# A change to a kernel

A Trainium2 kernel in raw Bass. Each change is traced through the code before it is run; then its result is given, and at the end why.

## The inputs

From the reference program:

~~~python
kernel_name = 'mk_prb_d1_jaxref_r4_9e46e3'
_drawn_inputs = setup_inputs
def setup_inputs(seed: int=0):
    np.random.seed(seed)
    _w = jnp.asarray
    def _L0_attn_setup():
        import jax, jax.numpy as jnp
        import numpy as np
        B, T, D, H = (2, 512, 256, 16)
        key = jax.random.key(seed)
        k0, k1, k2, k3 = jax.random.split(key, 4)
        s = 0.02
        return {'x': jax.random.normal(k0, (B, T, D), dtype=jnp.float32), 'Wqkv': jax.random.normal(k1, (3 * D, D), dtype=jnp.float32) * s, 'Wout': jax.random.normal(k2, (D, D), dtype=jnp.float32) * s, 'bout': jax.random.normal(k3, (D,), dtype=jnp.float32) * s}
    _L0_attn_in = _L0_attn_setup()
    def _L0_ffn_setup():
        import jax, jax.numpy as jnp
        import numpy as np
        BLOCK = 16
        _GRID = jnp.array([0.0, 0.5, 1.0, 1.5, 2.0, 3.0, 4.0, 6.0], dtype=jnp.float32)
        _MID = jnp.array([0.25, 0.75, 1.25, 1.75, 2.5, 3.5, 5.0], dtype=jnp.float32)
        def fp4_quant_dequant(x):
            shape = x.shape
            xb = x.reshape(shape[:-1] + (shape[-1] // BLOCK, BLOCK))
            scale = jnp.max(jnp.abs(xb), axis=-1, keepdims=True) / 6.0
            scale = jnp.maximum(scale, jnp.float32(1e-12))
            xn = xb / scale
            idx = jnp.searchsorted(_MID, jnp.abs(xn))
            q = _GRID[idx] * jnp.sign(xn) * scale
            return q.reshape(shape)
        def fp4_linear(x, w):
            xq = fp4_quant_dequant(x)
            wq = fp4_quant_dequant(w)
            return jnp.einsum('bsk,nk->bsn', xq, wq)
        key = jax.random.key(seed)
        k1, k2, k3, k4 = jax.random.split(key, 4)
        H, I = (256, 704)
        x = jax.random.normal(k1, (4, 1024, H), dtype=jnp.float32)
        w_gate = jax.random.normal(k2, (I, H), dtype=jnp.float32) * 0.02
        w_up = jax.random.normal(k3, (I, H), dtype=jnp.float32) * 0.02
        w_down = jax.random.normal(k4, (H, I), dtype=jnp.float32) * 0.02
        return {'x': x, 'w_gate': w_gate, 'w_up': w_up, 'w_down': w_down}
    _L0_ffn_in = _L0_ffn_setup()
    _d = {'L0_attn_x': _L0_attn_in['x'], 'L0_attn_Wqkv': _L0_attn_in['Wqkv'], 'L0_attn_Wout': _L0_attn_in['Wout'], 'L0_attn_bout': _L0_attn_in['bout'], 'L0_ffn_w_gate': _L0_ffn_in['w_gate'], 'L0_ffn_w_up': _L0_ffn_in['w_up'], 'L0_ffn_w_down': _L0_ffn_in['w_down']}
    _x0 = _d['L0_attn_x']
    _d['L0_attn_x'] = jax.random.normal(jax.random.fold_in(jax.random.key(seed), 1), (4, 2048, 256), dtype=_x0.dtype)
    del _x0
    return _d
def setup_inputs(seed=0):
    import zlib
    import numpy as np
    out = dict(_drawn_inputs(seed))
    spreads = {}
    factors = {'L0_attn_Wqkv': 8.0,
     'L0_attn_Wout': 8.0,
     'L0_attn_bout': 62.08,
     'L0_ffn_w_gate': 8.0,
     'L0_ffn_w_up': 8.0,
     'L0_ffn_w_down': 8.0}
    for name, (base, spread) in spreads.items():
        noise = np.random.default_rng([zlib.crc32(name.encode()), seed]).standard_normal(out[name].shape)
        drawn = base * np.exp(spread * noise) if base else spread * noise
        out[name] = jnp.asarray(drawn.astype(out[name].dtype))
    for name, factor in factors.items():
        out[name] = (out[name] * factor).astype(out[name].dtype)
    return out
~~~

## The kernel

This version passes the check below. Parts that the changes do not touch are left out, as marked.

~~~python
import struct
from contextlib import ExitStack
import concourse.bass as bass
from concourse import mybir
F32 = mybir.dt.float32
F32R = mybir.dt.float32r
BF16 = mybir.dt.bfloat16
F16 = mybir.dt.float16
I32 = mybir.dt.int32
ALU = mybir.AluOpType
ACT = mybir.ActivationFunctionType
AX_X = mybir.AxisListType.X
P = 128
B, T, D = 4, 2048, 256
H = 16
DH = D // H
I = 704
NTOK = B * T
KD = D // P
# ... lines 20 to 29 left out
HG = 4
NHG = H // HG
SLOT = 32
QC = 512
NQC = T // QC
NKB = T // P
PARTS = 2
SHIFT_PARTS = 2
ROWS = P // 2
STACK_AT = DH
UNIT = 2.0 ** 15
# ... lines 41 to 43 left out
GRP = 512
GT = GRP // P
ICH = I // 2
NCB = ICH // QBLK
PRIMED = 1
def prime(nc, semaphores):
    block = nc.Block()
# ... lines 51 to 72 left out
    def __init__(self, eng, sem, base, total):
        self.eng, self.sem, self.base, self.total, self.n = eng, sem, base, total, 0
# ... lines 75 to 90 left out
class GatedWeights:
    def __init__(self, nc, ctx, once, wts):
        def sb(name, shape, dt=F32):
            return ctx.enter_context(nc.sbuf_tensor(name, shape, dt))
# ... lines 95 to 100 left out
        self.cleared, self.ld = once("w_cleared"), [once(f"w_ld{k}") for k in range(3)]
# ... lines 102 to 111 left out
        for pair in range(ITILES // 2):
# ... lines 113 to 115 left out
    def clear(self, pool):
        pool.memset(self.w[0][:, 5 * D:], 0.0).then_inc(self.cleared, 1)
        pool.memset(self.w[1][:, 5 * D:], 0.0).then_inc(self.cleared, 1)
        pool.memset(self.w[2][:, :], 0.0).then_inc(self.cleared, 1)
    def load(self, sp, sources):
        full = (I // P) * P
        for k in range(2):
            sp.wait_ge(self.cleared, k + 1)
            sp.dma_start(self.w[k][:, 0:5 * D].rearrange("p (o k) -> p o k", k=D),
                         sources[k][0:full, :].rearrange("(o p) k -> p o k", p=P)).then_inc(self.ld[k], 16)
            sp.dma_start(self.w[k][0:I - full, 5 * D:], sources[k][full:I, :]).then_inc(self.ld[k], 16)
        sp.wait_ge(self.cleared, 3)
        sp.dma_start(self.w[2][:, :].rearrange("p (o n) -> p o n", o=KD)[:, :, 0:I],
                     sources[2].rearrange("(o p) n -> p o n", p=P)).then_inc(self.ld[2], 16)
# ... lines 130 to 164 left out
    def fill(self, pe, f, bank, banks, ident):
        k, sources, _, _ = self.fills[f]
        pe.wait_ge(self.quantised, k + 1)
        if f >= banks:
            pe.wait_ge(self.lo_made, f - banks + 1)
        for n, src in enumerate(sources):
            last = pe.transpose(bank[:, n * P:(n + 1) * P], src, ident[:, :])
        last.then_inc(self.filled, 1)
    def high(self, act, f, bank):
        _, _, hi, _ = self.fills[f]
        act.wait_ge(self.filled, f + 1)
        act.activation(hi, as_filled(bank, hi), ACT.Copy).then_inc(self.hi_made, 1)
    def low(self, dve, f, bank):
# ... lines 178 to 184 stand in the diff
        qkv_in = sb("qkv_in", [P, 3 * KD, D])
        out_in = sb("out_in", [P, KD, D])
        ones, spread = sb("w_ones", [P, P]), sb("w_spread", [P, 2, P])
        qk_amax, qk_floor, qk_scale = sb("w_qk_amax", [P, 2]), sb("w_qk_floor", [P, 2]), sb("w_qk_scale", [P, 2])
        banks = [ctx.enter_context(nc.psum_tensor(f"w_bank{i}", [P, 512], F32)) for i in range(4)]
        amax_bank = ctx.enter_context(nc.psum_tensor("w_amax_bank", [P, 512], F32))
# ... lines 191 to 197 left out
        block = ctx.enter_context(nc.Block())
        @block.gpsimd
        def _(pool):
            pool.memset(ident[:, :], 0.0).then_inc(identity_made, 1)
            pool.memset(ones[:, :], 1.0).then_inc(ones_made, 1)
            pool.wait_ge(identity_made, 1)
# ... lines 204 to 209 stand in the diff
            for o in range(KD):
                for hg in range(NHG):
# ... lines 212 to 235 left out
        def _(dve):
# ... lines 237 to 262 left out
            for f, (_, hi, lo, _, _) in enumerate(fills):
                if lo is not None:
                    dve.wait_ge(hi_made, f + 1)
# ... lines 266 to 272 stand in the diff
        def sb(name, shape, dt=F32):
            return ctx.enter_context(nc.sbuf_tensor(name, shape, dt))
        def two(name, shape, dt=F32):
            return [sb(f"{name}{p}", shape, dt) for p in range(2)]
        def sems(name):
            return [sem(f"{name}{p}") for p in range(2)]
# ... lines 279 to 282 left out
        var_eps = two("a_var_eps", [P, GT])
        xt_hi = two("a_xt_hi", [P, KD, GRP], F32R)
        xt_lo = two("a_xt_lo", [P, KD, GRP], F32R)
# ... lines 286 to 291 stand in the diff
        spare = [XT[:, kk, :] for kk in range(KD)] + [QK[:, o, :] for o in range(4)]
        consts = once("a_consts")
        x_ld, var_ready, rstd_ready, xn_ready, norm_st = (
            [once(f"a_x_ld{p}") for p in range(2)], sems("a_var_ready"), sems("a_rstd_ready"), sems("a_xn_ready"), sems("a_norm_st"))
        xt_ps, xt_hi_done, xt_lo_done = sems("a_xt_ps"), sems("a_xt_hi_done"), sems("a_xt_lo_done")
        qk_ps = [sems(f"a_qk_ps{h}_") for h in range(2)]
# ... lines 298 to 303 stand in the diff
        def over_groups(body):
            for g in range(groups):
                body(g // 2, g % 2, lambda k: g + k < groups)
        def later(r, p, k):
            return r + (p + k) // 2, (p + k) % 2
        prime(nc, primed)
        block = ctx.enter_context(nc.Block())
        @block.gpsimd
        def _(pool):
# ... lines 313 to 316 left out
            def make_rstd(r, p):
                pool.wait_ge(var_ready[p], r + 1 + PRIMED)
                pool.tensor_tensor(mean_rstd[p][:, :, 1], var_eps[p][:, :], minus_half[:, :], ALU.pow).then_inc(rstd_ready[p], 1)
            pool.memset(minus_half[:, :], -0.5).then_inc(consts, 1)
            pool.wait_ge(consts, 1)
            load_x(0, 0)
            load_x(0, 1)
# ... lines 324 to 340 stand in the diff
                ch = Chain(dve, dve_own, (r * 2 + p) * own + PRIMED, own)
                dve.wait_ge(x_ld[p], r * 16 + 16)
                for k in range(GT):
                    ins = dve.bn_stats(stats[p][:, k, :], x_in[p][:, k, :])
# ... lines 345 to 396 left out
        def _(pe):
            def turn(r, p):
# ... lines 399 to 401 left out
                for kk in range(KD):
                    for k in range(GT):
                        ins = pe.transpose(XT[:, kk, k * P:(k + 1) * P], xn[p][:, k, kk * P:(kk + 1) * P], ident[:, :])
                ins.then_inc(xt_ps[p], 1)
            turn(0, 0)
            def body(r, p, ahead):
                before = later(r, p, -1)
# ... lines 409 to 414 stand in the diff
                        for n, (w, m, kk) in enumerate(terms):
                            ins = pe.matmul(QK[:, o, :], w[:, kk, o * P:(o + 1) * P], m[:, kk, :],
                                            start=n == 0, stop=n == len(terms) - 1)
                    ins.then_inc(qk_ps[h][p], 1)
# ... lines 419 to 427 left out
                ins.then_inc(v_ps[p], 1)
            over_groups(body)
            last = later(0, 0, groups - 1)
# ... lines 431 to 436 stand in the diff
            def turned_high(r, p):
                act.wait_ge(xt_ps[p], r + 1 + PRIMED)
                act.activation(xt_hi[p][:, :, :], XT[:, :, :], ACT.Copy).then_inc(xt_hi_done[p], 1)
            act.wait_ge(consts, 1)
            turned_high(0, 0)
            def body(r, p, ahead):
                act.wait_ge(parts_st[p], r * (16 * 2 * PARTS) + PRIMED)
                for h in range(2):
                    s = slice(2 * h, 2 * h + 2)
                    act.wait_ge(qk_ps[h][p], r + 1 + PRIMED)
# ... lines 447 to 452 stand in the diff
            over_groups(body)
            for f in range(len(gated_w.fills)):
                gated_w.high(act, f, spare[f % len(spare)])
        @block.sync
        def _(sp):
            def store_norm(r, p):
# ... lines 459 to 464 stand in the diff
                g = r * 2 + p
                tokens = bass.ds(g * GRP, GRP)
                for k, done in enumerate((part0_done, part1_done)):
                    for h, name in enumerate(("q", "k")):
# ... lines 469 to 471 left out
                        sp.dma_start(dram[name][k, :, tokens].rearrange("(o p) t -> p o t", p=P),
                                     part[k][p][:, s, :]).then_inc(parts_st[p], 16)
                    if k == 1 and ahead(2):
                        store_norm(*later(r, p, 2))
# ... lines 476 to 487 stand in the diff
    for at, k in enumerate(order):
        eng.dma_start(dst[at * DH:(at + 1) * DH, :, :],
                      src[k, bass.ds(h * DH, heads * DH), tokens].rearrange("(h d) t -> d h t", d=DH)).then_inc(sem, 16)
def load_pairs(eng, dst, src, order, hg, tokens, sem):
    for e in range(2):
        for n, k in enumerate(order):
            at = e * ROWS + STACK_AT + n * DH
            eng.dma_start(dst[at:at + DH, :, :],
# ... lines 496 to 518 stand in the diff
            return ctx.enter_context(nc.sbuf_tensor(name, shape, dt))
        self.row_turned, self.minus_max = sb("m_row_turned", [P, P]), sb("m_minus_max", [P, P])
        self.minus_unit = sb("m_minus_unit", [P, 1])
        self.part = [sb(f"m_part{k}", [P, P], F16) for k in range(SHIFT_PARTS)]
        self.turned, self.negated = once("m_turned"), once("m_negated")
        self.part0, self.part1, self.st = once("m_part0"), once("m_part1"), once("m_st")
        self.primed = [self.turned, self.negated, self.part0, self.part1]
        self.dmas = SHIFT_PARTS * (P // SLOT)
# ... lines 527 to 534 left out
    def store(self, pool, n, dram):
        pool.wait_ge(self.part1, n + 1 + PRIMED)
        for k in range(SHIFT_PARTS):
            rows = dram["shift"][k, bass.ds(n * MAX_HEADS, MAX_HEADS), :].rearrange("h (i t) -> (h i) t", t=P)
            for a in range(P // SLOT):
                at = slice(a * SLOT, (a + 1) * SLOT)
                pool.dma_start(rows[:, at].rearrange("(c r) s -> r c s", r=SLOT),
                               self.part[k][at, :].rearrange("r (c s) -> r c s", s=SLOT)).then_inc(self.st, 16)
    def stored(self, eng, n):
        eng.wait_ge(self.st, 16 * self.dmas * (n + 1))
class Ahead:
    def __init__(self, nc, ctx, once, dram, x_rows, bout, last_shift):
        self.dram, self.x_rows, self.bout, self.last_shift = dram, x_rows, bout, last_shift
        self.primed = []
        def sem(name):
            self.primed.append(once(name))
            return self.primed[-1]
        def sems(name):
            return [sem(f"{name}{p}") for p in range(2)]
        def sb(name, shape, dt=F32):
            return ctx.enter_context(nc.sbuf_tensor(name, shape, dt))
        def two(name, shape, dt=F32):
            return [sb(f"{name}{p}", shape, dt) for p in range(2)]
        self.q_st, self.k_st = two("q_st", [P, HG // 2, QC], F16), two("k_st", [P, HG // 2, T], F16)
        self.quarter, self.future = sb("quarter", [P, SLOT], BF16), sb("future", [P, P], BF16)
        self.v_in, self.v_sb = sb("v_in", [P, NKB, D]), two("v_sb", [P, NKB, HG * SLOT])
        self.x_in, self.bias, self.norm = sb("x_in", [P, XRING, D]), sb("bias", [P, D]), sb("norm", [P, ALL, 2])
        self.consts, self.q_zeroed, self.bias_ld, self.norm_ld = once("consts"), once("q_zeroed"), once("bias_ld"), once("norm_ld")
        self.v_slots, self.k_units = once("v_slots"), [once(f"k_units{p}") for p in range(2)]
        self.group_ld, self.q_ld, self.v_ld, self.v_ready = sems("group_ld"), sems("q_ld"), sem("v_ld"), sem("v_ready")
# ... lines 565 to 614 left out
    def load_first(self, sp):
        sp.dma_start(self.norm[:, :, :], self.dram["norm"]).then_inc(self.norm_ld, 16)
        sp.dma_start(self.bias[:, :], self.bout.rearrange("(a n) -> a n", a=1).to_broadcast([P, D])).then_inc(self.bias_ld, 16)
        self.load_keys(sp, 0)
        sp.wait_ge(self.q_zeroed, 4)
        self.load_queries(sp, 0)
# ... lines 621 to 786 stand in the diff
        self.group = b * NHG + hg
        self.chunk = self.group * NQC + c
        self.diagonal = j >= c * (QC // P)
        self.skip = max(0, j * P - c * QC)
        self.width = QC - self.skip
        self.first, self.last = j == 0, (j + 1) * P == (c + 1) * QC
        self.early, self.late = [], []
TILES = T // P
ALL = B * TILES
MARKS = 40
STEP_COST = -85
# ... lines 798 to 808 left out
    ends, total = [], 0
# ... lines 810 to 812 left out
    at = 0
# ... lines 814 to 823 left out
DOWN_AT = (38, 4)
# ... lines 825 to 834 left out
def projected_at(t, side):
    g = t - PROJ_FROM
# ... lines 837 to 843 stand in the diff
    fb = D // QBLK
    hb = I // QBLK
    inside = sum(projected_at(t, side) is not None for t in range(ALL) for side in range(2))
    primed = []
    sem = loop_sems(primed)
    with ExitStack() as ctx:
        def sb(name, shape, dt=F32):
            return ctx.enter_context(nc.sbuf_tensor(name, shape, dt))
        def two(name, shape, dt=F32):
            return [sb(f"{name}{p}", shape, dt) for p in range(2)]
        def ps(name, shape):
            return ctx.enter_context(nc.psum_tensor(name, shape, F32))
        def sems(name):
            return [sem(f"{name}{p}") for p in range(2)]
        q_st, k_st, quarter, future, v_in, v_sb = ahead.q_st, ahead.k_st, ahead.quarter, ahead.future, ahead.v_in, ahead.v_sb
        probs = [[sb(f"probs{h}_{n}", [P, 2, QC]) for n in range(PROBS)] for h in range(2)]
        o_turned = two("o_turned", [P, QC])
# ... lines 861 to 872 stand in the diff
        xt_hi, xt_lo = sb("xt_hi", [P, KD * P], F32R), sb("xt_lo", [P, KD * P], F32R)
        gate_sb, below = two("gate_sb", [P, ICH]), two("below", [P, ICH])
# ... lines 875 to 879 left out
        consts, bias_ld, norm_ld = ahead.consts, ahead.bias_ld, ahead.norm_ld
        group_ld, q_ld, v_ld, v_ready, x_ld = ahead.group_ld, ahead.q_ld, ahead.v_ld, ahead.v_ready, ahead.x_ld
        scored, exped = sems("scored"), sems("exped")
# ... lines 883 to 892 left out
        dve_own, aside = sem("dve_own"), once("aside")
# ... lines 894 to 899 left out
        block = ctx.enter_context(nc.Block())
# ... lines 901 to 906 left out
            def store(m, tiles):
                sp.wait_ge(y_final, m + tiles + PRIMED)
                b, at = divmod(m, TILES)
                sp.dma_start(out_rows[bass.ds(m * P, tiles * P), :].rearrange("(k p) d -> p k d", p=P),
                             y[:, at:at + tiles, :]).then_inc(y_st, 16)
# ... lines 912 to 1316 left out
def bass_attention_beside_fp4_gated_layer(nc, x, Wqkv, Wout, bout, w_gate, w_up, w_down, out):
    x_rows = x.rearrange("b t d -> (b t) d")
    out_rows = out.rearrange("b t d -> (b t) d")
    dram = {
# ... lines 1321 to 1326 stand in the diff
    with ExitStack() as ctx:
        def sem(name):
            return ctx.enter_context(nc.semaphore(name))
        def loop_sems(primed):
# ... lines 1331 to 1334 left out
        def sb(name, shape, dt=F32):
            return ctx.enter_context(nc.sbuf_tensor(name, shape, dt))
        ident, exp_scale = sb("ident", [P, P]), sb("exp_scale", [P, 1])
        wts = {"out": sb("w_out", [P, NHG // 2, D])}
        for half in ("hi", "lo"):
# ... lines 1340 to 1355 stand in the diff
    import numpy as _np
    import concourse.bacc as _bacc
# ... lines 1358 to 1361 left out
    for name in _INS:
        a = _np.ascontiguousarray(inputs[name])
        arrays[f"in_{name}_dram"] = a
        args.append(nc.dram_tensor(f"in_{name}_dram", a.shape, _mybir.dt.from_np(a.dtype), kind="ExternalInput").ap())
    for i, (shape, dtype) in enumerate(_OUTS):
        dt = _mybir.dt.from_np(_np.dtype(dtype))
        args.append(nc.dram_tensor(f"out_{i}_dram", shape, dt, kind="ExternalOutput").ap())
# ... lines 1369 to 1372 left out
~~~

## The check

Each version is built for the chip and then run in the instruction-level simulator with its race detector on. The run must end, and the outputs must be finite and agree with the reference within bounds. A version can fail by a data race, a semaphore race, a deadlock, NaN or inf, wrong values, a read of memory that it has not written, or a refusal by the build. The simulator fills memory that was never written with NaN and refuses most reads of bytes that still belong to an earlier tile.

## Change 1, to the kernel above

~~~diff
--- before.py
+++ after.py
@@ -178,7 +178,7 @@
         _, _, hi, lo = self.fills[f]
         dve.wait_ge(self.hi_made, f + 1)
         dve.tensor_tensor(lo, as_filled(bank, hi), hi.bitcast(F32), ALU.subtract).then_inc(self.lo_made, 1)
-def weights_phase(nc, sem, wts, gated_w, ident, exp_scale, Wqkv, Wout, sources):
+def weights_phase(nc, sem, wts, gated_w, stacks, ident, exp_scale, Wqkv, Wout, sources):
     with ExitStack() as ctx:
         def sb(name, shape, dt=F32):
             return ctx.enter_context(nc.sbuf_tensor(name, shape, dt))
@@ -204,6 +204,8 @@
             pool.affine_select(out=ident[:, :], in_=ident[:, :], compare_op=ALU.not_equal, fill=1.0, base=0,
                                pattern=[[-1, P]], channel_multiplier=1).then_inc(identity_made, 1)
             gated_w.clear(pool)
+            pool.wait_ge(gated_w.cleared, 3)
+            stacks.clear(pool, 0)
         @block.sync
         def _(sp):
             sp.dma_start(qkv_in[:, :, :], Wqkv.rearrange("(o p) k -> p o k", p=P)).then_inc(qkv_ld, 16)
@@ -266,7 +268,8 @@
                     dve.tensor_tensor(lo, as_filled(banks[f][:, :], hi), hi.bitcast(F32), ALU.subtract)
             ch.close()
 SCALES_IN, STEPS_IN, ADD_IN, TAKE_IN = (0, 1, 5), (2, 6, 9), (3, 7, 10), (4, 8, 11)
-def projection_phase(nc, once, loop_sems, wts, gated_w, ident, x_rows, dram):
+FIRST_LOADS_IN = (7, 9)
+def projection_phase(nc, once, loop_sems, wts, gated_w, ident, x_rows, dram, stacks):
     primed = []
     sem = loop_sems(primed)
     with ExitStack() as ctx:
@@ -286,6 +289,8 @@
         part = [two(f"a_part{k}_", [P, 4, GRP], F16) for k in range(PARTS)]
         v_out = two("a_v", [P, GT, D])
         minus_half = sb("a_minus_half", [P, GT])
+        k_whole, k_diff = two("a_k", [P, 2, GRP]), sb("a_k_diff", [P, 2, GRP // 2])
+        diff_part = [two(f"a_k_diff_part{k}_", [P, 2, GRP // 2], F16) for k in range(PARTS)]
         XT = ctx.enter_context(nc.psum_tensor("a_XT", [P, KD, GRP], F32))
         QK = ctx.enter_context(nc.psum_tensor("a_QK", [P, 4, GRP], F32))
         V = ctx.enter_context(nc.psum_tensor("a_V", [P, GT, D], F32))
@@ -298,6 +303,8 @@
         part0_done = [sems(f"a_part0_done{h}_") for h in range(2)]
         part1_done = [sems(f"a_part1_done{h}_") for h in range(2)]
         parts_st, v_ps, v_done, v_st = sems("a_parts_st"), sems("a_v_ps"), sems("a_v_done"), sems("a_v_st")
+        k_copied, k_differenced, diff_st = sems("a_k_copied"), sems("a_k_differenced"), sems("a_diff_st")
+        diff_part0, diff_part1 = sems("a_diff_part0_"), sems("a_diff_part1_")
         dve_own, aside = sem("a_dve_own"), once("a_aside")
         own = 2
         groups = NTOK // GRP
@@ -324,17 +331,37 @@
             make_rstd(0, 0)
             make_rstd(0, 1)
             load_x(1, 0)
+            for p in range(2):
+                pool.wait_ge(rstd_ready[p], 1 + PRIMED)
+            stacks.clear(pool, 1)
+            stacks.masks(pool, ident)
+            def key_differences(r, p):
+                blocks = k_whole[p][:, :, :].rearrange("p o (n e k) -> p (o n) e k", e=2, k=PAIR)
+                before = later(r, p, -1)
+                pool.wait_ge(k_copied[p], r + 1 + PRIMED)
+                pool.wait_ge(diff_part1[before[1]], before[0] + 1 + PRIMED)
+                pool.tensor_tensor(k_diff[:, :, :].rearrange("p o (n k) -> p (o n) k", k=PAIR), blocks[:, :, 1, :],
+                                   blocks[:, :, 0, :], ALU.subtract).then_inc(k_differenced[p], 1)
+                pool.wait_ge(k_differenced[p], r + 1 + PRIMED)
+                pool.wait_ge(diff_st[p], r * (16 * PARTS) + PRIMED)
+                pool.tensor_copy(diff_part[0][p][:, :, :], k_diff[:, :, :]).then_inc(diff_part0[p], 1)
+                pool.wait_ge(diff_part0[p], r + 1 + PRIMED)
+                pool.tensor_tensor(diff_part[1][p][:, :, :], k_diff[:, :, :], diff_part[0][p][:, :, :], ALU.subtract) \
+                    .then_inc(diff_part1[p], 1)
             def body(r, p, ahead):
                 if ahead(2):
                     make_rstd(*later(r, p, 2))
                 if ahead(3):
                     load_x(*later(r, p, 3))
                 g = 2 * r + p
+                if g:
+                    key_differences(*later(r, p, -1))
                 if g in TAKE_IN:
                     gated_w.rescale(pool, TAKE_IN.index(g))
                 if g in SCALES_IN:
                     gated_w.normalise(pool, SCALES_IN.index(g))
             over_groups(body)
+            key_differences(*later(0, 0, groups - 1))
         @block.vector
         def _(dve):
             def statistics(r, p):
@@ -409,6 +436,8 @@
                 pe.wait_ge(xt_lo_done[p], r + 1 + PRIMED)
                 for h in range(2):
                     pe.wait_ge(part1_done[h][before[1]], before[0] + 1 + PRIMED)
+                    if h == 1:
+                        pe.wait_ge(k_copied[before[1]], before[0] + 1 + PRIMED)
                     for o in (2 * h, 2 * h + 1):
                         terms = [(w, m, kk) for kk in range(KD) for w, m in
                                  ((wts["qkv_hi"], xt_hi[p]), (wts["qkv_hi"], xt_lo[p]), (wts["qkv_lo"], xt_hi[p]))]
@@ -431,6 +460,8 @@
             for f in range(len(gated_w.fills)):
                 if f in (KD, KD + 2):
                     pe.wait_ge(part1_done[(f - KD) // 2][last[1]], last[0] + 1 + PRIMED)
+                if f == KD + 2:
+                    pe.wait_ge(k_copied[last[1]], last[0] + 1 + PRIMED)
                 gated_w.fill(pe, f, spare[f % len(spare)], len(spare), ident)
         @block.scalar
         def _(act):
@@ -447,6 +478,8 @@
                     act.activation(part[0][p][:, s, :], QK[:, s, :], ACT.Copy).then_inc(part0_done[h][p], 1)
                 if ahead(1):
                     turned_high(*later(r, p, 1))
+                act.wait_ge(k_differenced[p], r + PRIMED)
+                act.activation(k_whole[p][:, :, :], QK[:, 2:4, :], ACT.Copy).then_inc(k_copied[p], 1)
                 act.wait_ge(v_ps[p], r + 1 + PRIMED)
                 act.wait_ge(v_st[p], r * 16 + PRIMED)
                 act.activation(v_out[p][:, :, :], V[:, :, :], ACT.Copy).then_inc(v_done[p], 1)
@@ -459,6 +492,11 @@
                 sp.wait_ge(consts, 1)
                 sp.wait_ge(rstd_ready[p], r + 1 + PRIMED)
                 sp.dma_start(dram["norm"][:, bass.ds((r * 2 + p) * GT, GT), :], mean_rstd[p][:, :, :]).then_inc(norm_st[p], 16)
+            def store_differences(r, p):
+                for k, done in enumerate((diff_part0, diff_part1)):
+                    sp.wait_ge(done[p], r + 1 + PRIMED)
+                    sp.dma_start(dram["kd"][k, :, bass.ds((r * 2 + p) * GRP // 2, GRP // 2)].rearrange("(o p) t -> p o t", p=P),
+                                 diff_part[k][p][:, :, :]).then_inc(diff_st[p], 16)
             store_norm(0, 0)
             store_norm(0, 1)
             def body(r, p, ahead):
@@ -476,12 +514,21 @@
                 sp.wait_ge(consts, 1)
                 sp.wait_ge(v_done[p], r + 1 + PRIMED)
                 sp.dma_start(dram["v"][:, bass.ds(g * GT, GT), :], v_out[p][:, :, :]).then_inc(v_st[p], 16)
+                if g:
+                    store_differences(*later(r, p, -1))
+                if g in FIRST_LOADS_IN:
+                    for half in range(2):
+                        sp.wait_ge(parts_st[half], T // GRP // 2 * (16 * 2 * PARTS) + PRIMED)
+                        sp.wait_ge(diff_st[half], T // GRP // 2 * (16 * PARTS) + PRIMED)
+                    stacks.load(sp, 0, FIRST_LOADS_IN.index(g), dram)
             over_groups(body)
+            store_differences(*later(0, 0, groups - 1))
             for p in range(2):
                 rounds = groups // 2
                 sp.wait_ge(norm_st[p], 16 * rounds + PRIMED)
                 sp.wait_ge(parts_st[p], 16 * 2 * PARTS * rounds + PRIMED)
                 sp.wait_ge(v_st[p], 16 * rounds + PRIMED)
+                sp.wait_ge(diff_st[p], 16 * PARTS * rounds + PRIMED)
 Q_STACK, K_STACK = (0, 1, 0), (0, 0, 1)
 STACK_DMAS = 2 * len(Q_STACK)
 def load_stack(eng, dst, src, order, h, heads, tokens, sem):
@@ -496,23 +543,67 @@
                           src[k, hg * HG * DH:(hg + 1) * HG * DH, tokens].rearrange("(p e d) t -> e d p t", e=2, d=DH)[e]) \
                 .then_inc(sem, 16)
 PAIR = P // 2
-MAX_Q, MAX_K = Q_STACK, K_STACK
-MAX_ROWS = 3 * DH
-MAX_SECOND = P // 2
 MAX_LOAD = 2
-MAX_KEYS = 1024
-MAX_BUFS = 4
-MAX_EXCESS = 8
-MAX_LEAD = 2
+MAX_COLS = T // 2
+MAX_HALF = MAX_COLS // 2
+MAX_EXCESS = 6
+MAX_LEAD = 1
 MAX_HEADS = 8
+class MaxUnit:
+    def __init__(self, block, buf, at):
+        self.block, self.buf, self.at = block, buf, at
+        self.cols = (block + 1) * PAIR
+        self.banks = [(buf, b) for b in range(at // MAX_HALF, (at + self.cols - 1) // MAX_HALF + 1)]
+        self.cuts = [(c, min(self.cols, c + MAX_HALF)) for c in range(0, self.cols, MAX_HALF)]
 def max_units():
     units = []
-    for i in range(NKB):
-        for k0 in range(0, (i + 1) * P, MAX_KEYS):
-            units.append((i, k0, min(MAX_KEYS, (i + 1) * P - k0), k0 > 0))
-    units.sort(key=lambda unit: -unit[2])
-    half = len(units) // 2
-    return [unit for pair in zip(units[:half], units[:half - 1:-1]) for unit in pair]
+    wide = [(i, NKB + NKB // 2 - 1 - i) for i in range(NKB - 1, NKB - NKB // 4 - 1, -1)]
+    narrow = [(i, NKB // 2 - 1 - i) for i in range(NKB // 2 - 1, NKB // 4 - 1, -1)]
+    for n, pair in enumerate(wide):
+        units += [MaxUnit(i, buf, 0) for buf, i in enumerate(pair)]
+        if n % 2 == 0:
+            units += [MaxUnit(i, buf, at) for buf in range(2) for at, i in zip((0, MAX_HALF), narrow[n + buf])]
+    return units
+class MaxStacks:
+    def __init__(self, once, shared):
+        self.shared = shared
+        self.q, self.k = ([tile[:, p * T:(p + 1) * T].bitcast(F16).rearrange("p (h t) -> p h t", h=MAX_LOAD) for p in range(2)]
+                          for tile in shared)
+        self.cleared, self.ld = once("m_cleared"), [once(f"m_stack_ld{p}") for p in range(2)]
+        self.dmas = 2 * (len(Q_STACK) + len(K_STACK))
+    def allocate(self, nc, ctx, once):
+        self.masked, self.future = (ctx.enter_context(nc.sbuf_tensor("m_masked", [P, P], BF16)),
+                                    ctx.enter_context(nc.sbuf_tensor("m_future", [P, PAIR], BF16)))
+        self.consts = once("m_consts")
+    def clear(self, pool, which):
+        for e in range(2):
+            if which or e:
+                pool.wait_ge(self.cleared, 2 * which + e)
+            pool.memset(self.shared[which][e * ROWS + SLOT:(e + 1) * ROWS, :], 0.0).then_inc(self.cleared, 1)
+    def masks(self, pool, ident):
+        pool.wait_ge(self.cleared, 4)
+        pool.memset(self.future[:, :], 0.0).then_inc(self.consts, 1)
+        pool.tensor_copy(self.masked[:, :], ident[:, :]).then_inc(self.consts, 1)
+        pool.wait_ge(self.consts, 2)
+        for e in range(2):
+            rows = slice(e * PAIR, (e + 1) * PAIR)
+            pool.affine_select(out=self.future[rows, :], in_=self.future[rows, :], compare_op=ALU.is_ge, fill=-1e30, base=0,
+                               pattern=[[-1, PAIR]], channel_multiplier=1).then_inc(self.consts, 1)
+        pool.affine_select(out=self.masked[PAIR:P, 0:PAIR], in_=self.masked[PAIR:P, 0:PAIR], compare_op=ALU.is_ge, fill=1.0,
+                           base=PAIR - 2, pattern=[[0, PAIR]], channel_multiplier=-1).then_inc(self.consts, 1)
+        pool.affine_select(out=self.masked[PAIR:P, PAIR:P], in_=self.masked[PAIR:P, PAIR:P], compare_op=ALU.is_ge, fill=0.0,
+                           base=PAIR - 2, pattern=[[0, PAIR]], channel_multiplier=-1).then_inc(self.consts, 1)
+        pool.wait_ge(self.consts, 6)
+        pool.affine_select(out=self.future[PAIR:P, :], in_=self.future[PAIR:P, :], compare_op=ALU.is_ge, fill=-1e30, base=PAIR - 2,
+                           pattern=[[0, PAIR]], channel_multiplier=-1).then_inc(self.consts, 1)
+        pool.wait_ge(self.consts, 7)
+    def load(self, sp, b, load, dram):
+        p, head = load % 2, load * MAX_LOAD
+        sp.wait_ge(self.cleared, 4)
+        load_stack(sp, self.q[p], dram["q"], Q_STACK, head, MAX_LOAD, bass.ds(b * T, T), self.ld[p])
+        load_stack(sp, self.k[p], dram["k"], K_STACK, head, MAX_LOAD, bass.ds(b * T, T), self.ld[p])
+        load_stack(sp, self.q[p][ROWS:P, :, :], dram["q"], Q_STACK, head, MAX_LOAD, bass.ds(b * T, T), self.ld[p])
+        load_stack(sp, self.k[p][ROWS:P, :, 0:T // 2], dram["kd"], K_STACK, head, MAX_LOAD, bass.ds(b * T // 2, T // 2), self.ld[p])
 class LastShift:
     def __init__(self, nc, ctx, once):
         def sb(name, shape, dt=F32):
@@ -621,166 +712,126 @@
         self.load_values(sp, 0)
         self.load_tile(sp, 0)
         self.load_tile(sp, 1)
-def shift_phase(nc, once, loop_sems, ident, dram, ahead, last_shift):
+def shift_phase(nc, once, loop_sems, dram, ahead, last_shift, stacks, ident):
     units = max_units()
-    assert len(units) % MAX_EXCESS == 0 and MAX_HEADS * NKB == P
-    split = MAX_KEYS // P
+    assert sorted(unit.block for unit in units) == list(range(NKB)) and MAX_HEADS * NKB == P
     primed = []
     sem = loop_sems(primed)
     with ExitStack() as ctx:
         def sb(name, shape, dt=F32):
             return ctx.enter_context(nc.sbuf_tensor(name, shape, dt))
-        def two(name, shape, dt=F32):
-            return [sb(f"{name}{p}", shape, dt) for p in range(2)]
-        def sems(name, n=2):
-            return [sem(f"{name}{p}") for p in range(n)]
-        q_diff, q_st, k_st = (two("m_q_diff", [P, MAX_LOAD, T], F16), two("m_q", [P, MAX_LOAD, T], F16),
-                              two("m_k", [P, MAX_LOAD, T], F16))
-        excess = [sb(f"m_excess{u}", [P, MAX_KEYS // 2]) for u in range(MAX_EXCESS)]
-        row_max, second_max = sb("m_row_max", [P, MAX_HEADS, NKB]), sb("m_second_max", [P, MAX_HEADS, NKB - split])
+        q_st, k_st, masked, future = stacks.q, stacks.k, stacks.masked, stacks.future
+        excess = [sb(f"m_excess{u}", [P, MAX_COLS]) for u in range(MAX_EXCESS)]
+        row_max = sb("m_row_max", [P, MAX_HEADS, NKB])
         row_turned = last_shift.row_turned
-        ident_bf, future, zero = sb("m_ident", [P, P], BF16), sb("m_future", [P, P], BF16), sb("m_zero", [P, 1], F16)
-        S = [ctx.enter_context(nc.psum_tensor(f"m_S{u}", [P, MAX_KEYS // 2], F32)) for u in range(MAX_BUFS)]
-        DIFF = [ctx.enter_context(nc.psum_tensor(f"m_DIFF{u}", [P, MAX_KEYS // 2], F32)) for u in range(MAX_BUFS)]
-        consts, zeroed, stack_ld, stack_free = once("m_consts"), [once(f"m_zeroed{p}") for p in range(2)], sems("m_stack_ld"), sems("m_stack_free")
-        q_ld, q_negated = sems("m_q_ld"), sems("m_q_negated")
-        differed, exceeded = sems("m_differed", MAX_BUFS), sems("m_exceeded", MAX_BUFS)
-        scored, reduced = sems("m_scored", MAX_BUFS), sems("m_reduced", MAX_EXCESS)
-        joined, turned, negated = sem("m_joined"), last_shift.turned, last_shift.negated
-        aside = once("m_aside")
+        S = [ctx.enter_context(nc.psum_tensor(f"m_S{u}", [P, MAX_COLS], F32)) for u in range(2)]
+        DIFF = [ctx.enter_context(nc.psum_tensor(f"m_DIFF{u}", [P, MAX_COLS], F32)) for u in range(2)]
+        stack_free = [sem(f"m_stack_free{p}") for p in range(2)]
+        differed, exceeded, scored, reduced = sem("m_differed"), sem("m_exceeded"), sem("m_scored"), sem("m_reduced")
+        turned, negated = last_shift.turned, last_shift.negated
+        unit_made, aside = once("m_unit_made"), once("m_aside")
         rounds = H // MAX_HEADS
         loads = MAX_HEADS // MAX_LOAD
         per_load = MAX_LOAD * len(units)
-        load_dmas = len(MAX_Q) + 2 * len(MAX_K)
         prime(nc, primed + ahead.primed + last_shift.primed)
         block = ctx.enter_context(nc.Block())
         def loads_before(n, load):
             return n * (loads // 2) + load // 2
-        round_units = [(h, *unit) for h in range(MAX_HEADS) for unit in units]
-        def uses(n, u, bufs):
-            return n * (len(round_units) // bufs) + u // bufs + 1
+        round_units = [(h, unit) for h in range(MAX_HEADS) for unit in units]
+        total = B * rounds * len(round_units)
+        def before(n, u):
+            return n * len(round_units) + u
+        def holders(n, u):
+            banks = set(round_units[u][1].banks)
+            for back in range(1, len(units)):
+                if before(n, u) >= back and banks & set(round_units[u - back][1].banks):
+                    return before(n, u) - back + 1
+            return 0
         @block.gpsimd
         def _(pool):
-            rows = slice(MAX_SECOND, MAX_SECOND + MAX_ROWS)
-            pool.memset(ident_bf[:, :], 0.0).then_inc(consts, 1)
-            pool.memset(future[:, :], 0.0).then_inc(consts, 1)
-            pool.memset(zero[:, :], 0.0).then_inc(consts, 1)
-            pool.memset(last_shift.minus_unit[:, :], -1.0 / UNIT).then_inc(consts, 1)
-            pool.wait_ge(consts, 4)
-            pool.affine_select(out=ident_bf[:, :], in_=ident_bf[:, :], compare_op=ALU.not_equal, fill=1.0, base=0,
-                               pattern=[[-1, P]], channel_multiplier=1).then_inc(consts, 1)
-            pool.affine_select(out=future[:, :], in_=future[:, :], compare_op=ALU.is_ge, fill=-1e30, base=0,
-                               pattern=[[-1, P]], channel_multiplier=1).then_inc(consts, 1)
-            def negate(n, load):
-                p = load % 2
-                pool.wait_ge(q_ld[p], loads_before(n, load) * (16 * len(MAX_Q)) + 16 * len(MAX_Q) + PRIMED)
-                pool.wait_ge(stack_free[p], loads_before(n, load) + PRIMED)
-                pool.tensor_tensor(q_diff[p][rows, :, :], zero[rows, 0:1].unsqueeze(2).to_broadcast([MAX_ROWS, MAX_LOAD, T]),
-                                   q_st[p][rows, :, :], ALU.subtract).then_inc(q_negated[p], 1)
-            def store(n, negates):
-                for p in range(2):
-                    pool.wait_ge(q_negated[p], negates + PRIMED)
+            pool.memset(last_shift.minus_unit[:, :], -1.0 / UNIT).then_inc(unit_made, 1)
+            pool.wait_ge(unit_made, 1)
+            ahead.fill(pool, ident)
+            for n in range(B * rounds - 1):
                 last_shift.split(pool, n)
                 last_shift.store(pool, n, dram)
                 last_shift.stored(pool, n)
-            pool.wait_ge(consts, 6)
-            for load in range(2):
-                negate(0, load)
-            ahead.fill(pool, ident)
-            for n in range(B * rounds - 1):
-                for load in range(2, loads):
-                    negate(n, load)
-                for load in range(2):
-                    negate(n + 1, load)
-                store(n, loads_before(n + 1, 1) + 1)
-            for load in range(2, loads):
-                negate(B * rounds - 1, load)
-            for p in range(2):
-                pool.wait_ge(q_negated[p], loads_before(B * rounds, 0) + PRIMED)
             ahead.place_v(pool, 0)
         @block.sync
         def _(sp):
-            for b in range(B):
-                for r in range(rounds):
-                    n = b * rounds + r
-                    for load in range(loads):
-                        p = load % 2
-                        sp.wait_ge(zeroed[p], 3)
-                        sp.wait_ge(stack_free[p], loads_before(n, load) + PRIMED)
-                        head = r * MAX_HEADS + load * MAX_LOAD
-                        load_stack(sp, q_st[p][MAX_SECOND:P, :, :], dram["q"], MAX_Q, head, MAX_LOAD, bass.ds(b * T, T), q_ld[p])
-                        load_stack(sp, k_st[p][:, :, 0:T - PAIR], dram["k"], MAX_K, head, MAX_LOAD, bass.ds(b * T + PAIR, T - PAIR),
-                                   stack_ld[p])
-                        load_stack(sp, k_st[p][MAX_SECOND:P, :, :], dram["k"], MAX_K, head, MAX_LOAD, bass.ds(b * T, T), stack_ld[p])
-                        load_stack(sp, q_diff[p], dram["q"], MAX_Q, head, MAX_LOAD, bass.ds(b * T, T), stack_ld[p])
+            for n in range(B * rounds):
+                b, r = divmod(n, rounds)
+                for load in range(loads):
+                    if n or load >= 2:
+                        sp.wait_ge(stack_free[load % 2], loads_before(n, load) + PRIMED)
+                        stacks.load(sp, b, r * loads + load, dram)
             ahead.load_first(sp)
         @block.tensor
         def _(pe):
-            def product(out, q, h, i, k0, keys, mask):
-                of = k_st[h // MAX_LOAD % 2][:, h % MAX_LOAD, k0:k0 + 2 * keys].rearrange("r (n k) -> r n k", k=P)[:, :, 0:PAIR]
-                ins = pe.matmul(out[:, 0:keys], q[:, h % MAX_LOAD, i * P:(i + 1) * P], of, start=True, stop=mask is None)
-                if mask is not None:
-                    ins = pe.matmul(out[:, keys - PAIR:keys], ident_bf[:, :], mask, start=False, stop=True)
-                return ins
-            def differences(n, u):
-                h, i, k0, keys, _ = round_units[u]
+            def difference(n, u, c0, c1):
+                h, unit = round_units[u]
+                pe.matmul(DIFF[unit.buf][:, unit.at + c0:unit.at + c1],
+                          q_st[h // MAX_LOAD % 2][PAIR:P, h % MAX_LOAD, unit.block * P:(unit.block + 1) * P],
+                          k_st[h // MAX_LOAD % 2][PAIR:P, h % MAX_LOAD, c0:c1], start=True, stop=c1 < unit.cols)
+            def score(n, u, c0, c1):
+                h, unit = round_units[u]
+                k = k_st[h // MAX_LOAD % 2][0:PAIR, h % MAX_LOAD, :].rearrange("r (n k) -> r n k", k=P)[:, :, 0:PAIR]
+                pe.matmul(S[unit.buf][:, unit.at + c0:unit.at + c1],
+                          q_st[h // MAX_LOAD % 2][0:PAIR, h % MAX_LOAD, unit.block * P:(unit.block + 1) * P],
+                          k[:, c0 // PAIR:c1 // PAIR, :], start=True, stop=c1 < unit.cols)
+            def masks(out, unit, rows, done):
+                end = unit.at + unit.cols
+                pe.matmul(out[unit.buf][:, end - PAIR:end], masked[rows, :], future[rows, :],
+                          start=False, stop=True).then_inc(done, 1)
+            def difference_ready(n, u):
+                h, unit = round_units[u]
                 if u % per_load == 0:
                     load = h // MAX_LOAD
-                    pe.wait_ge(stack_ld[load % 2], loads_before(n, load) * (16 * load_dmas) + 16 * load_dmas + PRIMED)
-                    pe.wait_ge(q_negated[load % 2], loads_before(n, load) + 1 + PRIMED)
-                pe.wait_ge(exceeded[u % MAX_BUFS], uses(n, u - MAX_BUFS, MAX_BUFS) + PRIMED)
-                product(DIFF[u % MAX_BUFS], q_diff[h // MAX_LOAD % 2], h, i, k0, keys // 2,
-                        future[:, PAIR:P] if k0 + keys == (i + 1) * P else None).then_inc(differed[u % MAX_BUFS], 1)
-            def scores(n, u):
-                h, i, k0, keys, _ = round_units[u]
-                last = u - MAX_BUFS
-                pe.wait_ge(reduced[last % MAX_EXCESS], uses(n, last, MAX_EXCESS) + PRIMED)
-                product(S[u % MAX_BUFS], q_st[h // MAX_LOAD % 2], h, i, k0, keys // 2,
-                        future[:, 0:PAIR] if k0 + keys == (i + 1) * P else None).then_inc(scored[u % MAX_BUFS], 1)
-            pe.wait_ge(consts, 6)
-            for b in range(B):
-                for r in range(rounds):
-                    n = b * rounds + r
-                    for u in range(MAX_LEAD):
-                        differences(n, u)
-                    for u in range(len(round_units)):
-                        if u + MAX_LEAD < len(round_units):
-                            differences(n, u + MAX_LEAD)
-                        scores(n, u)
+                    pe.wait_ge(stacks.ld[load % 2], (loads_before(n, load) + 1) * (16 * stacks.dmas))
+                pe.wait_ge(exceeded, holders(n, u) + PRIMED)
+            pe.wait_ge(stacks.consts, 7)
+            for g in range(-MAX_LEAD, total):
+                later, now = g + MAX_LEAD, g
+                lead = divmod(later, len(round_units)) if later < total else None
+                at = divmod(now, len(round_units)) if now >= 0 else None
+                lead_cuts = round_units[lead[1]][1].cuts if lead else []
+                cuts = round_units[at[1]][1].cuts if at else []
+                if lead:
+                    difference_ready(*lead)
+                if at:
+                    pe.wait_ge(reduced, holders(*at) + PRIMED)
+                for c in range(max(len(lead_cuts), len(cuts))):
+                    if c < len(lead_cuts):
+                        difference(*lead, *lead_cuts[c])
+                    if c < len(cuts):
+                        score(*at, *cuts[c])
+                if lead:
+                    masks(DIFF, round_units[lead[1]][1], slice(PAIR, P), differed)
+                if at:
+                    masks(S, round_units[at[1]][1], slice(0, PAIR), scored)
         @block.scalar
         def _(act):
-            for b in range(B):
-                for r in range(rounds):
-                    n = b * rounds + r
-                    for u, (h, i, k0, keys, _) in enumerate(round_units):
-                        act.wait_ge(differed[u % MAX_BUFS], uses(n, u, MAX_BUFS) + PRIMED)
-                        act.wait_ge(reduced[u % MAX_EXCESS], uses(n, u - MAX_EXCESS, MAX_EXCESS) + PRIMED)
-                        act.activation(excess[u % MAX_EXCESS][:, 0:keys // 2], DIFF[u % MAX_BUFS][:, 0:keys // 2], ACT.Relu) \
-                            .then_inc(exceeded[u % MAX_BUFS], 1)
+            for n in range(B * rounds):
+                for u, (h, unit) in enumerate(round_units):
+                    act.wait_ge(differed, before(n, u) + 1 + PRIMED)
+                    if before(n, u) >= MAX_EXCESS:
+                        act.wait_ge(reduced, before(n, u) - MAX_EXCESS + 1 + PRIMED)
+                    act.activation(excess[before(n, u) % MAX_EXCESS][:, 0:unit.cols],
+                                   DIFF[unit.buf][:, unit.at:unit.at + unit.cols], ACT.Relu).then_inc(exceeded, 1)
         @block.vector
         def _(dve):
-            for p in range(2):
-                for stack in (q_diff[p], q_st[p], k_st[p]):
-                    dve.memset(stack[:, :, :].bitcast(F32), 0.0).then_inc(zeroed[p], 1)
-            for b in range(B):
-                for r in range(rounds):
-                    n = b * rounds + r
-                    for u, (h, i, k0, keys, second) in enumerate(round_units):
-                        larger = excess[u % MAX_EXCESS][:, 0:keys // 2]
-                        column = second_max[:, h, i - split:i - split + 1] if second else row_max[:, h, i:i + 1]
-                        dve.wait_ge(scored[u % MAX_BUFS], uses(n, u, MAX_BUFS) + PRIMED)
-                        dve.wait_ge(exceeded[u % MAX_BUFS], uses(n, u, MAX_BUFS) + PRIMED)
-                        dve.sem_inc(stack_free[h // MAX_LOAD % 2] if (u + 1) % per_load == 0 else aside, 1)
-                        dve.tensor_tensor_reduce(larger, S[u % MAX_BUFS][:, 0:keys // 2], larger, 1.0, -3e38, ALU.add, ALU.max,
-                                                 column).then_inc(reduced[u % MAX_EXCESS], 1)
-                    for buf in range(MAX_EXCESS):
-                        dve.wait_ge(reduced[buf], uses(n, len(round_units) - 1, MAX_EXCESS) + PRIMED)
-                    dve.tensor_tensor(row_max[:, :, split:NKB], row_max[:, :, split:NKB], second_max[:, :, :],
-                                      ALU.max).then_inc(joined, 1)
-                    dve.wait_ge(joined, n + 1 + PRIMED)
-                    dve.wait_ge(negated, n + PRIMED)
-                    dve.transpose(row_turned[:, :], row_max[:, :, :].rearrange("p h i -> p (h i)")).then_inc(turned, 1)
-                    dve.wait_ge(turned, n + 1 + PRIMED)
+            for n in range(B * rounds):
+                for u, (h, unit) in enumerate(round_units):
+                    larger = excess[before(n, u) % MAX_EXCESS][:, 0:unit.cols]
+                    dve.wait_ge(scored, before(n, u) + 1 + PRIMED)
+                    dve.wait_ge(exceeded, before(n, u) + 1 + PRIMED)
+                    dve.sem_inc(stack_free[h // MAX_LOAD % 2] if (u + 1) % per_load == 0 else aside, 1)
+                    dve.tensor_tensor_reduce(larger, S[unit.buf][:, unit.at:unit.at + unit.cols], larger, 1.0, -3e38,
+                                             ALU.add, ALU.max, row_max[:, h, unit.block:unit.block + 1]).then_inc(reduced, 1)
+                dve.wait_ge(reduced, before(n, len(round_units)) + PRIMED)
+                dve.wait_ge(negated, n + PRIMED)
+                dve.transpose(row_turned[:, :], row_max[:, :, :].rearrange("p h i -> p (h i)")).then_inc(turned, 1)
+                dve.wait_ge(turned, n + 1 + PRIMED)
 class Step:
     def __init__(self, n, b, hg, c, j):
         self.n, self.b, self.hg, self.c, self.j = n, b, hg, c, j
@@ -837,7 +888,7 @@
     if g < 0 or g % TILES >= PROJ_TILES:
         return None
     return g // TILES * TILES + 2 * (g % TILES) + side
-def main_phase(nc, once, loop_sems, wts, ident, exp_scale, out_rows, dram, ahead, last_shift):
+def main_phase(nc, once, loop_sems, wts, ident, exp_scale, out_rows, dram, ahead, last_shift, shared):
     steps = attention_steps()
     chunks = B * NHG * NQC
     last_step = [st.n for st in steps if st.last]
@@ -861,12 +912,12 @@
         o_sum = sb("o_sum", [P, QC // SLOT, DH + 1])
         o_rsum = sb("o_rsum", [P, QC // SLOT])
         o_packed = sb("o_packed", [P, T])
-        o_heads = sb("o_heads", [P, NHG // 2, T])
+        o_heads = shared[0][:, :].rearrange("p (g t) -> p g t", t=T)
         S = [ps(f"S{h}", [P, 2, QC]) for h in range(2)]
         O = [ps(f"O{e}", [P, QC]) for e in range(2)]
         F = [ps(f"F{f}", [P, 512]) for f in range(2)]
         x_in, bias, norm = ahead.x_in, ahead.bias, ahead.norm
-        y = sb("y", [P, TILES, D])
+        y = shared[1][:, :].rearrange("p (n d) -> p n d", d=D)
         xn = sb("xn", [P, D])
         x_scale, x_rscale, x_amax = sb("x_scale", [P, fb]), sb("x_rscale", [P, fb]), sb("x_amax", [P, fb])
         x_norm, x_fp4, x_step, h_step = sb("x_norm", [P, D]), sb("x_fp4", [P, D]), sb("x_step", [P, D]), sb("h_step", [P, I])
@@ -1321,6 +1372,7 @@
         "norm": nc.dram_tensor("s_norm", (P, NTOK // P, 2), F32, kind="Internal").ap(),
         "q": nc.dram_tensor("s_q", (PARTS, D, NTOK), F16, kind="Internal").ap(),
         "k": nc.dram_tensor("s_k", (PARTS, D, NTOK), F16, kind="Internal").ap(),
+        "kd": nc.dram_tensor("s_kd", (PARTS, D, NTOK // 2), F16, kind="Internal").ap(),
         "v": nc.dram_tensor("s_v", (P, NTOK // P, D), F32, kind="Internal").ap(),
         "shift": nc.dram_tensor("s_shift", (SHIFT_PARTS, B * H, T), F16, kind="Internal").ap(),
     }
@@ -1340,16 +1392,19 @@
             wts["gate_" + half] = sb("w_gate_" + half, [P, KD, IPAD], F32R)
             wts["up_" + half] = sb("w_up_" + half, [P, KD, IPAD], F32R)
             wts["down_" + half] = sb("w_down_" + half, [P, ITILES, D], F32R)
+        shared = [sb(f"shared{n}", [P, 2 * T]) for n in range(2)]
+        stacks = MaxStacks(sem, shared)
+        stacks.allocate(nc, ctx, sem)
         with ExitStack() as first:
             for half in ("hi", "lo"):
                 wts["qkv_" + half] = first.enter_context(nc.sbuf_tensor("w_qkv_" + half, [P, KD, 3 * D], F32R))
             gated_w = GatedWeights(nc, first, sem, wts)
-            weights_phase(nc, sem, wts, gated_w, ident, exp_scale, Wqkv, Wout, (w_gate, w_up, w_down))
-            projection_phase(nc, sem, loop_sems, wts, gated_w, ident, x_rows, dram)
+            weights_phase(nc, sem, wts, gated_w, stacks, ident, exp_scale, Wqkv, Wout, (w_gate, w_up, w_down))
+            projection_phase(nc, sem, loop_sems, wts, gated_w, ident, x_rows, dram, stacks)
         last_shift = LastShift(nc, ctx, sem)
         ahead = Ahead(nc, ctx, sem, dram, x_rows, bout, last_shift)
-        shift_phase(nc, sem, loop_sems, ident, dram, ahead, last_shift)
-        main_phase(nc, sem, loop_sems, wts, ident, exp_scale, out_rows, dram, ahead, last_shift)
+        shift_phase(nc, sem, loop_sems, dram, ahead, last_shift, stacks, ident)
+        main_phase(nc, sem, loop_sems, wts, ident, exp_scale, out_rows, dram, ahead, last_shift, shared)
 _INS = ['L0_attn_x', 'L0_attn_Wqkv', 'L0_attn_Wout', 'L0_attn_bout', 'L0_ffn_w_gate', 'L0_ffn_w_up', 'L0_ffn_w_down']
 _OUTS = [((4, 2048, 256), 'float32')]
 def kernel(**inputs):
~~~

### Trace

1. The hunks, in order.
- weights_phase takes `stacks`; Pool calls `stacks.clear(pool, 0)` after `gated_w.clear`.
- projection_phase: new `k_whole` x2, `k_diff`, `diff_part` 2x2, five semaphore pairs; Pool gains `clear(pool, 1)`, `masks`, `key_differences`; PE gains `k_copied` waits; ScalarE copies `QK[:, 2:4, :]`; SP stores `kd` and issues stack loads at g = 7 and 9.
- `MaxUnit` and `MaxStacks` are new, `max_units` is rewritten; shift_phase is rewritten with counters in place of per-buffer semaphores.
- main_phase places `o_heads` and `y` on `shared`; DRAM `kd` is added; `shared` is allocated outside all phases.

2. Stack bytes. Each `shared` tile is [128, 4096] fp32; each half of 2048 words, viewed as F16, is [128, 2, 2048]. `load_stack` writes 3 blocks of DH = 16: rows 0–47, and 64–111 for the upper half. `clear` zeroes rows 32–63 and 96–127. A K = 64 matmul reads 0–63 or 64–127: every row is loaded or zeroed. In the upper half `k` holds only columns 0–1023, and `difference` reads `c0:c1` up to 16·64 = 1024. No unwritten byte is read.

3. Does a load overtake a clear? `cleared` goes 1, 2 in the weights phase, then `clear(pool, 1)` waits 2 and 3 and reaches 4. `load` begins with `sp.wait_ge(self.cleared, 4)`. Ordered.

4. Masks. `consts`: memset and copy give 2; two selects on `future` and two on `masked` give 6; the last gives 7. The values for S: masked rows 0–63 are the identity, so query m < 64 gets -1e30 where n > m, and m >= 64 gets 0. For DIFF: row 127 of `masked` becomes 1 on columns 0–63 and 0 on 64–127, and `future[127]` becomes -1e30, so every query m < 64 is masked; 64+p is masked where n > p; query 127 needs no mask. That takes the select's channel as relative to the slice, which `slice(e * PAIR, ...)` assumes; the Trainium skill does not say. Values correct on that reading.

5. Units. wide = (15,8),(14,9),(13,10),(12,11); narrow = (7,0),(6,1),(5,2),(4,3). The order is 15, 8, 7, 0, 6, 1, 14, 9, 13, 10, 5, 2, 4, 3, 12, 11: sixteen distinct blocks, so the assert holds. Widest cols = 1024; cuts are 512, one bank each; narrow units have at most 512 columns at 0 or 512. S and DIFF take 2·2 + 2·2 = 8 banks, all of PSUM, and the printed part allocates no other PSUM in this phase.

6. Accumulation. Each cut starts its own bank with `start=True`; the mask adds into the last bank with `start=False`. The PSUM page states `first_mm` clears a whole bank on the quadrants written; no second open group shares a bank. DIFF uses rows 64–127 throughout and S rows 0–63, so two row tiles never write one bank together.

7. Does `holders` protect a bank? Unit 15 of a later head: the previous holder of buf 0 is block 12, back 2. Block 14 (both banks of buf 0): latest is block 0, back 3; the count covers earlier block 7 too. Smallest back is 2. The difference for g+1 therefore needs exceeded through g-1 at most, and the score for g needs reduced through g-2: both come from earlier PE steps. ScalarE needs `reduced >= before - 5`. At the last trip, total = 1024, `lead` is None and only the score runs. No cycle.

8. Loads in shift. `dmas` = 12 and `load` issues 4·3. Load 2 waits `stack_free[0] >= 1 + PRIMED`; that comes at u = 31, after waits on `scored` and `exceeded` for u, so PE has finished with the stack. PE waits 192, 384 and so on, and later loads cannot be in flight before the earlier count was used.

9. `row_max`: DVE waits `reduced` n·128+128, transposes, then waits `turned` before the next round overwrites. The removed `joined` belonged to the removed `second_max`.

10. `key_differences`. `k_whole` [P,2,512] becomes [P,8,2,64] and `k_diff` becomes [P,8,64]: shapes agree, all in SBUF, so Pool may use them. Group 0: `later(0,0,-1)` = (-1, 1), wait 1, met by the priming. `k_diff` is reused after the previous `diff_part1`; `diff_part[0][p]` after `diff_st`; `k_whole[p]` after `k_differenced >= r + PRIMED`.

11. Deadlock in projection? PE's second half of qk(g) waits for k_copied(g-1); ScalarE gives it after turned_high(g), whose transposes precede qk(g). k_copied(g+1) needs differenced(g-1), from Pool body g, after make_rstd(g+2). The hidden DVE body supplies var_ready; part1(g+1) needs k_copied(g). Nothing printed closes a cycle.

12. First loads at g = 7 read batch 0, groups 0–3. SP waits `parts_st >= 2·64 + 1` and `diff_st >= 2·32 + 1` on both halves. Could later stores fill the count? Round 2 is produced only after ScalarE waited r·64 and Pool r·32, so those totals belong to rounds 0 and 1. kd columns `(2r+p)·256` match the load's 0–1023.

13. ScalarE's new read of QK banks 2–3 follows `part0_done[1]`; DVE can be reading the same banks for part 1. Nothing printed orders the two. Both are reads, so no bytes can differ by memory ordering; yet the PSUM page says ScalarE and VectorE reading one bank and quadrant together raise a collision. Whether the check counts two reads is not settled by the printed lines; this stays open. Against PE writes the copy is covered by `k_copied` waits, also before fill KD+2, which lands on QK bank 2.

14. Space. Shift drops six 8 KiB stacks and old excess; main trades `o_heads` and `y` (16 KiB each) for `shared`. Projection grows by 32 KiB plus 8 + 2 + 4 KiB and small masks; its hidden allocations prevent a total.

15. Aliasing in main: `o_heads` is [P,2,2048] and `y` [P,16,256], both exact fits. The stacks' last load is consumed by PE before shift ends.

16. Forecast: the counters, masks and lifetimes close, so a pass is likeliest. The riskiest new access is the `k_whole` copy beside DVE's read of QK: `pe.wait_ge(k_copied[before[1]], ...)` closes its write side, while the paired read remains the main doubt, followed by projection space.

Verdict before the run: it passes the check (chance of passing: 69 in 100).

### Result

The version failed with a data race.

~~~text
PsumBankConflict: PSUM bank conflict (core 0): DVE READ(a_QK) and the earlier Activation READ(a_QK) both use PSUM bank 4, partitions 0-31, and nothing orders them: the earlier instruction is Activation instruction #9 and engine DVE is only synchronized with Activation instructions through #7.
Prior Instruction I-2035 : ACT Activation wait:S[a_k_differenced0]>=1 out=[dt.float32@a_k0_set:[[1024, 128], [1, 1024]]] in=[dt.float32@a_QK_set+1024:[[2048, 128], [1, 1024]], 0, 1, 0] func=ActivationFunctionType.Copy  update:S[a_k_copied0]++1
Current Instruction I-534 : DVE TensorTensor wait:S[a_part0_done1_0]>=2 out=[dt.float16@a_part1_0_set+1024:[[2048, 128], [1, 1024]]] in=[dt.float32@a_QK_set+1024:[[2048, 128], [1, 1024]], dt.float16@a_part0_0_set+1024:[[2048, 128], [1, 1024]]] op=AluOpType.subtract  update:S[a_part1_done1_0]++1
~~~

## Trying a fix

Step 13 found it: ScalarE's `k_whole` copy, waiting `a_k_differenced0`, and DVE's subtraction, waiting `a_part0_done1_0`, both read `a_QK+1024`, PSUM bank 4, unordered. The repair must wait for `part1_done[1][p]` before copying; the existing `k_copied` waits then still protect both banks from PE.

~~~diff
--- before.py
+++ after.py
@@ -480,4 +480,5 @@
                     turned_high(*later(r, p, 1))
                 act.wait_ge(k_differenced[p], r + PRIMED)
+                act.wait_ge(part1_done[1][p], r + 1 + PRIMED)
                 act.activation(k_whole[p][:, :, :], QK[:, 2:4, :], ACT.Copy).then_inc(k_copied[p], 1)
                 act.wait_ge(v_ps[p], r + 1 + PRIMED)
~~~

DVE's read of QK banks 2 and 3 ends before the copy starts, and PE overwrites them only after `k_copied`. `turned_high` for the next group stays ahead of the new wait, so DVE's low part is not held up by it. The main new risk is a cycle through left-out DVE lines, which seems small because part 1 needs only the same group's products and part 0. A later fault in space, masks or the rewritten shift phase may still show. Chance of passing: 83 in 100.

The patched version passed the check.

The run confirms that ordering ScalarE's copy behind VectorE's subtraction ends the bank conflict and closes no cycle in the simulator; it was not run on a chip. The patch cures the fault, giving up the overlap of those two reads. "The repair must wait for `part1_done[1][p]` before copying" is too narrow: what is needed is an order between the reads. That "DVE's low part is not held up" and that "part 1 needs only the same group's products and part 0" rest on left-out lines.

## Why change 1 failed

Two engines' reads of one PSUM bank and quadrant need an order of their own. The PSUM page of the Trainium skill measures ScalarE-read with VectorE-read there as raising `PSUM_COLLISION` on 20 of 20 executes, with colliding reads mostly returning wrong data.

Before the change, `part0_done` put ScalarE's only printed reads of QK inside the group loop ahead of VectorE's, and PE's `part1_done` waits held back the refill.

The trace in hindsight. Step 13 reached the exact pair, then left it open because "Whether the check counts two reads is not settled by the printed lines", although it had just cited the skill page under which two reads collide. That page names reads against reads outright, so the step should have ended as the finding. Its ground "Both are reads, so no bytes can differ by memory ordering" is no comfort either, because colliding reads mostly return wrong data.

Step 16 then ranked a pass first. It called the write side closed by `k_copied`, which concerns PE's later writes and does nothing for the paired read. It also listed projection space as a doubt; the build accepted the version, so space was not the fault. The counts in steps 5, 7, 8 and 12 recount correctly, and the patched version passed with them unchanged.

To carry over. When a change adds an access by one engine to a PSUM bank and quadrant that another engine also accesses, look for a wait, or a chain of waits, that orders the two accesses, even if both are reads. Waits that protect only against the next matmul do not order two such reads.
